# A change to a kernel

A Trainium2 kernel in raw Bass. Each change is traced through the code before it is run; then its result is given, and at the end why.

## The inputs

From the reference program:

~~~python
kernel_name = 'mk_xattn_ffn_d2_seqx_r8_961a6f'
~~~

The reference program's inputs, by name, type and shape:

~~~text
x: float32 [16, 128, 128]
ctx_1024: float32 [16, 128, 128]
fside_BxSxS2_0: float32 [16, 128, 128]
mask_BxSxS2_ik1: int32 [16, 128, 128]
L0_xattn_wq_k: float32 [128, 128]
L0_xattn_wq_b: float32 [128]
L0_xattn_wk_k: float32 [128, 128]
L0_xattn_wk_b: float32 [128]
L0_xattn_wv_k: float32 [128, 128]
L0_xattn_wv_b: float32 [128]
L0_xattn_wo_k: float32 [128, 128]
L0_xattn_wo_b: float32 [128]
L0_ffn_w_gate: float32 [512, 128]
L0_ffn_w_up: float32 [512, 128]
L0_ffn_w_down: float32 [128, 512]
L1_xattn_ln_gamma: float32 [128]
L1_xattn_ln_beta: float32 [128]
L1_xattn_w_q: float32 [128, 1024]
L1_xattn_w_kv: float32 [128, 2048]
L1_xattn_w_out: float32 [1024, 128]
L1_xattn_b_out: float32 [128]
L1_xattn_gate: float32 [1]
L1_ffn_router_w: float32 [8, 128]
L1_ffn_w_gate: float32 [8, 256, 128]
L1_ffn_w_up: float32 [8, 256, 128]
L1_ffn_w_down: float32 [8, 128, 256]
~~~

## The kernel

This version passes the check below. Parts that the changes do not touch are left out, as marked.

~~~python
from contextlib import ExitStack
import concourse.bass as bass
from concourse import mybir
F32 = mybir.dt.float32
F32R = mybir.dt.float32r
BF16 = mybir.dt.bfloat16
I32 = mybir.dt.int32
ALU = mybir.AluOpType
ACT = mybir.ActivationFunctionType
AX_X = mybir.AxisListType.X
P = 128
NB = 16
GB = 4
NG = NB // GB
T = GB * P
H = 16
D0 = P // H
D1 = 64
INNER1 = H * D1
C1 = INNER1 // P
HG = 4
NHG = H // HG
UNITS0 = GB * NHG
F0 = 512
CF = F0 // P
E = 8
# ... lines 27 to 33 left out
MAGIC = 12582912.0
# ... lines 35 to 37 left out
def heads_of(i):
    return [2 * (HG * (i // 2) + n) + i % 2 for n in range(HG)]
class Event:
    def __init__(self, sem, n):
        self.sem, self.n, self.made = sem, n, 0
    def at(self, g, k=1):
        return g * self.n + k
    def on(self, ins, by=1):
        self.made += by
        return ins.then_inc(self.sem, by)
class Ring:
    def __init__(self, banks, units, read_by):
        self.banks, self.usual, self.units, self.read_by = banks, banks, units, read_by
        self.at = {u: n for n, u in enumerate(units)}
        assert len(self.at) == len(units)
    def bank(self, unit):
        return self.banks[self.at[unit] % len(self.banks)]
    def more_banks(self, banks):
        self.banks = self.usual + banks
    def wait_free(self, pe, unit, g):
        n = self.at[unit] - len(self.banks)
        if n >= 0:
            event, k = self.read_by(self.units[n])
            pe.wait_ge(event.sem, event.at(g, k))
def attention_steps(u):
    return [("T", u)] + [("S", u + 2)] * (u + 2 < UNITS0) + [("O", u - 1)] * (u > 0)
ATTENTION_START = [("S", 0), ("S", 1)]
ALL_ATTENTION = ATTENTION_START + [s for u in range(UNITS0) for s in attention_steps(u)] + [("O", UNITS0 - 1)]
def chunk_steps(c, side):
# ... lines 67 to 75 stand in the diff
           + [("combine", 7), ("quant", 7), ("turn_quant", 1.5)]
           + [(("ffn", j, i), 2.7) for j in range(GB) for i in range(2)])
B_SLOTS = ([("norm", 4), ("norm_again", 3), ("norm_affine", 2), ("turn", 1.5), ("project", 5), ("chunk_start", 4)]
           + [(("chunk", c, side), 3.5) for c in range(C1) for side in range(2)]
# ... lines 80 to 83 left out
def merged(*sequences):
    out = []
    for n, (name, slots) in enumerate(sequences):
        total, at = sum(w for _, w in slots), 0
        for k, (slot, w) in enumerate(slots):
            out.append((at / total, n, k, name, slot))
            at += w
# ... lines 91 to 97 stand in the diff
    stack = ExitStack()
    with stack:
        def sb(name, shape, dt=F32):
            return stack.enter_context(nc.sbuf_tensor(name, shape, dt))
# ... lines 102 to 104 left out
        def event(name, n=1):
            events[name] = Event(sem(name), n)
            return events[name]
        def pair(name, n):
            return sb(name + "_hi", [P, n], F32R), sb(name + "_lo", [P, n], F32R)
        ident = sb("ident", [P, P])
        ident_b = sb("ident_b", [P, P], BF16)
# ... lines 112 to 118 stand in the diff
        w_slot = sb("w_slot", [P, SLOTS, 2, 3, P], F32R)
        fw_g, fw_u, fw_d = (sb(n, [P, F0], BF16) for n in ("fw_g", "fw_u", "fw_d"))
# ... lines 121 to 126 left out
        bv_b, bo_b, gamma_b, beta_b = (sb(n, [P, P]) for n in ("bv_b", "bo_b", "gamma_b", "beta_b"))
# ... lines 128 to 134 left out
        a_t = pair("a_t", T)
        a_c = pair("a_c", T)
        qk_3 = [sb("q_3", [P, 3, T], BF16), sb("k_3", [P, 3, T], BF16)]
# ... lines 138 to 153 stand in the diff
        mh, h127, s_down = (sb(n, [P, GB]) for n in ("mh", "h127", "s_down"))
        qx = sb("qx", [P, GB, P])
        qxT = sb("qxT", [P, T], BF16)
        hqT = [sb(f"hqT{i}", [P, CF * P], BF16) for i in range(2)]
# ... lines 158 to 161 left out
        b_t = pair("b_t", T)
# ... lines 163 to 166 left out
            "p (c m n) -> p c m n", c=2, m=3) for i in range(2)]
        v1 = sb("v1", [P, GB, H, D1])
# ... lines 169 to 176 stand in the diff
        above, same = sb("above", [P, GB, E, E]), sb("same", [P, GB, E, E])
        cr = sb("cr", [P, GB, E])
# ... lines 179 to 182 left out
        hp = [pair(f"hp{i}", T) for i in range(2)]
        acc = sb("acc", [P, T])
        xo = sb("xo", [P, GB, P])
        bank = [stack.enter_context(nc.psum_tensor(f"bank{i}", [P, 512], F32)) for i in range(8)]
        yT = acc
        chunks_dram = nc.dram_tensor("chunks_in_parts", [C1 + NCH, P, 6 * P], F32).ap()
        stacked_dram = [nc.dram_tensor(n, [H, TERMS, D0, T], BF16).ap() for n in ("q_stacked", "k_stacked")]
        x_in, ctx_in, gp_in, mask_in, ctxb_in, out_done = (
            event(n, k) for n, k in (("x_in", 16), ("ctx_in", 16), ("gp_in", 16), ("mask_in", 16),
# ... lines 192 to 204 stand in the diff
        a_hquant, a_hturned, a_hT, a_down, a_out = (
            event(n, GB) for n in ("a_hquant", "a_hturned", "a_hT", "a_down", "a_out"))
        b_var, b_rstd, b_normed = event("b_var", 3), event("b_rstd", 3), event("b_normed", 2)
        b_turned, b_hi, b_lo = event("b_turned", 4), event("b_hi", 2), event("b_lo", 2)
        b_chi, b_clo = event("b_chi"), event("b_clo")
# ... lines 210 to 218 stand in the diff
        b_g, b_u, b_tanh, b_gated, b_hidden, b_hhi, b_hlo, b_y = (
            event(n, NCH) for n in ("b_g", "b_u", "b_tanh", "b_gated", "b_hidden", "b_hhi", "b_hlo", "b_y"))
        b_cspread, b_cin, b_ycomb = event("b_cspread", E), event("b_cin", E), event("b_ycomb", E)
        b_acc, b_out = event("b_acc", E - 1), event("b_out")
        a_step, b_step = event("a_step", A_STEPS), event("b_step", B_STEPS)
        consts_in, small_in, f_in, hi_made, set_up, f_summed, f_total, s_set, group_met, round_hi, round_lo = (
            sem(n) for n in ("consts_in", "small_in", "f_in", "hi_made", "set_up", "f_summed",
# ... lines 226 to 233 stand in the diff
                return {"v": a_v, "wo": a_wo_read, "qxT": a_quantT}[u], 1
            kind, j = u[0], u[1]
            return {"S": a_exp, "T": a_gT_in, "g": a_gated, "u": a_hidden, "h": a_hT}[kind], j + 1
        def b_read(u):
            if u in ("xT", "x3T"):
                return b_lo, 1 + (u == "x3T")
            if u in ("x3", "lg", "cT", "fin"):
                return {"x3": b_x3, "lg": b_lshift, "cT": b_cT, "fin": b_out}[u], 1
# ... lines 242 to 248 stand in the diff
        for j in range(GB):
            ffn_units.append(("h", j))
            if j + 1 < GB:
                ffn_units += [("g", j + 1), ("u", j + 1)]
        expert_units = [("g", 0), ("u", 0)]
        for n in range(NCH):
            if n % CE == CE - 1:
# ... lines 256 to 266 stand in the diff
        over_tiles = lambda ap: ap.unsqueeze(1).to_broadcast([P, GB, ap.shape[1]])
        rows_of = lambda dram, g: dram[bass.ds(g * GB, GB)].rearrange("b s d -> s b d")
        of = lambda j, n=P: slice(j * n, (j + 1) * n)
        SMALL = [(wq, w_q), (wk, w_k), (wv, w_v), (wo, w_o), (routerT, w_r), (wv1, w_v1)]
        FFN = [(fwgT, fw_g), (fwuT, fw_u), (fwdT, fw_d)]
        small_at, at = [], 0
        for src in [w[0] for w in SMALL + FFN]:
# ... lines 274 to 311 left out
        def _(sp):
# ... lines 313 to 318 left out
            for dst, src in constants:
                sp.dma_start(dst, src).then_inc(consts_in, 16)
            for (src, _), dst in zip(SMALL, small_at):
                sp.dma_start(dst, src).then_inc(small_in, 16)
            for (src, _), dst in zip(FFN, f_at):
                sp.dma_start(dst, src).then_inc(f_in, 16)
# ... lines 325 to 353 left out
            def a(g, s):
# ... lines 355 to 359 left out
                elif s == "project":
# ... lines 361 to 365 left out
                    for n, dst in enumerate((q_st, k_st)):
                        for side in range(2):
                            src = stacked_dram[n].rearrange("(j s) c d t -> s (c d) j t", s=2)[side]
                            stack_in.on(sp.dma_start(dst[64 * side:64 * side + 64, :, :], src), 16)
            def next_chunk(g, n, ahead):
                i = C1 + n + SLOTS
                if i < C1 + NCH or ahead:
                    sp.wait_ge(b_y.sem, b_y.at(g, n + 1))
                    chunk(i % (C1 + NCH))
            def b(g, s):
                ahead = not is_group(g, NG - 1)
# ... lines 377 to 383 stand in the diff
                    for c in (C1 - 2, C1 - 1):
                        sp.wait_ge(b_wout.sem, b_wout.at(g, c + 1))
                        chunk(c + SLOTS)
# ... lines 387 to 396 left out
        def _(pe):
            mm = nc.tensor.matmul
# ... lines 399 to 405 left out
            def turn(dst, src):
                for j in range(GB):
                    last = nc.tensor.transpose(dst[:, of(j)], src[:, j, :], ident[:, :])
                return last
            pe.wait_ge(f_summed, 1)
            mm(bank[0][:, 0:3], ones[:, :], f_sum[:, :], start=True, stop=True).then_inc(f_total, 1)
            pe.wait_ge(set_up, SET_UP)
            def attend(g, steps):
                for kind, u in steps:
                    j, heads = u // NHG, heads_of(u % NHG)
                    if kind != "O":
                        ring_a.wait_free(pe, (kind, u), g)
                        dst = ring_a.bank((kind, u))
                    if kind == "S":
                        mm(dst[:, :].rearrange("p (h n) -> p h n", h=HG), ident_b[:, :],
                           neg[:, j:j + 1, :].to_broadcast([P, HG, P]), start=True, stop=False, skip_group_check=True)
                        for n, h in enumerate(heads):
                            rows, slot = slice(64 * (h % 2), 64 * (h % 2) + 64), h // 2
                            last = mm(dst[:, of(n)], q_st[rows, slot, of(j)], k_st[rows, slot, of(j)],
                                      start=False, stop=n == HG - 1, skip_group_check=True)
                        a_scored.on(last)
                    elif kind == "T":
                        pe.wait_ge(a_weighted.sem, a_weighted.at(g, u + 1))
# ... lines 429 to 439 stand in the diff
                pe.wait_ge(e.sem, e.at(g, 16 * (i // SLOTS + 1)))
            def chunk_step(g, s):
                kind, c = s[0], s[1]
                if kind not in "OW":
                    ring_b.wait_free(pe, s, g)
                    dst = ring_b.bank(s)
# ... lines 446 to 450 left out
                elif kind == "S":
                    h = c
                    c, half = h // 2, of(h % 2, D1)
                    pe.wait_ge(b_q.sem, b_q.at(g, c + 1))
                    pe.wait_ge(b_k.sem, b_k.at(g, c + 1))
                    for j in range(GB):
                        last = mm(dst[:, of(j)], q1T[c % 2][half, of(j)], k1T[c % 2][half, of(j)], start=True, stop=True)
# ... lines 458 to 476 stand in the diff
                                      start=c == 0, stop=c == C1 - 1))
            def a(g, s):
                if s == "turn":
                    pe.wait_ge(a_normed.sem, a_normed.at(g))
                    a_turned.on(turn(ring_a.bank("xT"), a_n))
                elif s == "project":
                    ring_a.wait_free(pe, "q", g)
                    pe.wait_ge(a_lo.sem, a_lo.at(g, 1))
                    a_projected.on(product(ring_a.bank("q")[:, :], cols(w_q, of(0)), cols(a_t, of(0, T))))
                    ring_a.wait_free(pe, "k", g)
                    pe.wait_ge(a_clo.sem, a_clo.at(g))
                    a_projected.on(product(ring_a.bank("k")[:, :], cols(w_k, of(0)), cols(a_c, of(0, T))))
                    ring_a.wait_free(pe, "v", g)
                    for j in range(GB):
                        last = product(ring_a.bank("v")[:, of(j)], cols(a_c, of(j)), cols(w_v, of(0)))
                    a_projected.on(last)
                elif s == "attend_start":
                    pe.wait_ge(stack_in.sem, stack_in.at(g, 4 * 16))
                    pe.wait_ge(a_masks.sem, a_masks.at(g))
                    pe.wait_ge(a_v.sem, a_v.at(g))
                    attend(g, ATTENTION_START)
                elif s[0] == "attend":
# ... lines 499 to 507 stand in the diff
                        last = product(ring_a.bank("wo")[:, of(j)], cols(a_t, of(j)), cols(w_o, of(0)))
                    a_wo_done.on(last)
                elif s == "turn_quant":
                    ring_a.wait_free(pe, "qxT", g)
                    pe.wait_ge(a_quant.sem, a_quant.at(g))
                    a_turned.on(turn(ring_a.bank("qxT"), qx))
                elif s[0] == "ffn":
                    def gate_up(j):
                        for n, w in (("g", fw_g), ("u", fw_u)):
                            ring_a.wait_free(pe, (n, j), g)
# ... lines 518 to 522 left out
                    elif s[2]:
                        ring_a.wait_free(pe, ("h", j), g)
                        pe.wait_ge(a_hquant.sem, a_hquant.at(g, j + 1))
                        for c in range(CF):
                            last = nc.tensor.transpose(ring_a.bank(("h", j))[:, of(c)], hid[j % 2][:, of(c)], ident[:, :])
                        a_hturned.on(last)
                        if j + 1 < GB:
                            gate_up(j + 1)
                        pe.wait_ge(a_hT.sem, a_hT.at(g, j + 1))
# ... lines 532 to 538 stand in the diff
                pe.wait_ge(b_hlo.sem, b_hlo.at(g, n + 1))
                if n % CE == 0 and n:
# ... lines 541 to 543 left out
            def b(g, s):
# ... lines 545 to 547 left out
                elif s == "project":
                    pe.wait_ge(b_lo.sem, b_lo.at(g, 1))
# ... lines 550 to 569 left out
                elif s == "turn_x3":
                    ring_b.wait_free(pe, "x3T", g)
# ... lines 572 to 574 left out
                    pe.wait_ge(b_lo.sem, b_lo.at(g, 2))
                    for j in range(GB):
                        last = product(ring_b.bank("lg")[:, of(j, E)], cols(b_t, of(j)), cols(w_r, of(0, E)))
                    b_logits.on(last)
                elif s[0] == "expert":
                    n = s[1]
                    def gate_up(n):
                        come(g, C1 + n)
                        for part, (kind, done) in enumerate((("g", b_g), ("u", b_u))):
                            ring_b.wait_free(pe, (kind, n), g)
                            done.on(product(ring_b.bank((kind, n))[:, :], weight(C1 + n, part), cols(b_t, of(0, T))))
                    e = n // CE
                    if s[2] == 0:
                        if n == 0:
# ... lines 589 to 591 left out
                            for j in range(GB):
                                last = nc.tensor.transpose(
# ... lines 594 to 612 left out
        def _(act):
            act.wait_ge(consts_in, 16 * N_CONSTANTS)
            act.wait_ge(small_in, 16 * len(SMALL))
            for (_, w), src in zip(SMALL, small_at):
                nc.scalar.copy(w[0][:, :], src).then_inc(hi_made, 1)
# ... lines 618 to 620 left out
            nc.scalar.mul(bq_s[:, :], bq_c[:, :], D0 ** -0.5).then_inc(set_up, 1)
            def set_up_round(r):
                act.wait_ge(round_come[r % 2], 16 * (r // 2 + 1))
                if r >= 2:
                    act.wait_ge(round_out[r % 2], 16 * (r // 2))
# ... lines 626 to 646 stand in the diff
                    act.wait_ge(b_summed.sem, b_summed.at(g, h - 1))
                b_pT_in.on(nc.scalar.copy(b_pT[h % 2][:, :], ring_b.bank(("T", h))[:, :]))
            def query(g, c):
# ... lines 650 to 659 stand in the diff
                    a_chi.on(nc.scalar.copy(a_c[0][:, :], ca[:, :]))
                elif s == "turn":
                    act.wait_ge(a_turned.sem, a_turned.at(g, 1))
# ... lines 663 to 670 left out
                        exp_a(g, u)
# ... lines 672 to 681 stand in the diff
                        act.wait_ge(a_gate_up.sem, a_gate_up.at(g, 2 * j + 1))
# ... lines 683 to 695 left out
            def b(g, s):
# ... lines 697 to 713 left out
                elif s[0] == "chunk":
                    c, side = s[1:]
                    h = 2 * c + side
                    turned_in_b(g, h)
                    if side and c + 2 < C1:
# ... lines 719 to 725 stand in the diff
                    act.wait_ge(b_wout.sem, b_wout.at(g, C1))
# ... lines 727 to 734 left out
                elif s[0] == "expert":
                    n = s[1]
                    def gate(n):
                        act.wait_ge(b_g.sem, b_g.at(g, n + 1))
                        if n >= 2:
                            act.wait_ge(b_gated.sem, b_gated.at(g, n - 1))
# ... lines 741 to 754 left out
                    else:
                        act.wait_ge(b_hidden.sem, b_hidden.at(g, n + 1))
# ... lines 757 to 761 left out
        def _(pool):
            def inverse_root(g, var, rstd, k, dst, src):
# ... lines 764 to 771 stand in the diff
                a_weighted.on(nc.gpsimd.tensor_tensor(
                    a_g[u % 2][:, :, :], a_p[u % 2][:, :, :], gp[:, j:j + 1, :].to_broadcast([P, HG, P]), ALU.mult))
# ... lines 774 to 784 left out
            def b(g, s):
                if s == "norm":
# ... lines 787 to 792 stand in the diff
                    n = s[1] if s != "finish" else NCH + 1
# ... lines 794 to 807 left out
        def _(dve):
            v = nc.vector
            tt, ts, stt = v.tensor_tensor, v.tensor_scalar, v.scalar_tensor_tensor
            steps_of = []
            def then(g, ins):
                step = steps_of[-1]
                step.on(ins)
                dve.wait_ge(step.sem, step.at(g, (step.made - 1) % step.n + 1))
# ... lines 816 to 821 stand in the diff
            v.tensor_copy(expert_sel[:, :], expert_sel_f[:, :]).then_inc(set_up, 1)
            for n, ((_, w), src) in enumerate(zip(SMALL, small_at)):
# ... lines 824 to 826 left out
            for n in range(3):
                last = v.tensor_reduce(f_sum[:, n:n + 1], f_at[n], AX_X, ALU.add, apply_absolute_value=True)
            last.then_inc(f_summed, 1)
            dve.wait_ge(f_total, 1)
            ts(f_mean[:, :], bank[0][:, 0:3], 1.0 / (P * F0), 1e-5, ALU.mult, ALU.max).then_inc(f_summed, 1)
            dve.wait_ge(f_summed, 2)
            v.reciprocal(f_inv[:, :], f_mean[:, :]).then_inc(f_summed, 1)
            ts(f_c[:, :], f_mean[:, :], 1.0 / 127.0, None, ALU.mult).then_inc(f_summed, 1)
            dve.wait_ge(f_summed, 4)
            ts(f_c[:, 0:1], f_c[:, 0:1], 0.5, None, ALU.mult)
            for step in range(3):
                for n, (_, w) in enumerate(FFN):
                    if step == 0:
                        last = ts(f_at[n], f_at[n], f_inv[:, n:n + 1], 1.0, ALU.mult, ALU.min)
                    elif step == 1:
                        last = ts(f_at[n], f_at[n], -1.0, MAGIC, ALU.max, ALU.add)
                    else:
                        last = ts(w[:, :], f_at[n], MAGIC, None, ALU.subtract)
                if step < 2:
                    last.then_inc(f_summed, 1)
                    dve.wait_ge(f_summed, 5 + step)
            def set_up_round(r):
                dve.wait_ge(round_hi, r + 1)
                tt(slots_of(r)[:, :, 1].rearrange("p c m n -> p c (m n)"),
                   round_in[r % 2][:, :, :, :].rearrange("p c m n -> p c (m n)"),
                   slots_of(r)[:, :, 0].rearrange("p c m n -> p c (m n)").bitcast(F32), ALU.subtract).then_inc(round_lo, 1)
            v.memset(f_sum[:, :], 0.0).then_inc(set_up, 1)
            def norm(g, dst, src, st, mv, ve, rs, xc, var, rstd, k, done):
# ... lines 855 to 857 left out
                for j in range(GB):
                    last = v.bn_aggr(mv[:, j, :], st[:, j, :])
                then(g, last)
                var.on(ts(ve[:, :], mv[:, :, 1], EPS, None, ALU.add))
# ... lines 862 to 870 stand in the diff
                then(g, v.tensor_copy(dst[1], rest))
                done(tt(dst[2], rest, dst[1], ALU.subtract))
            def maxima(g, u, scored, ring, done, nm):
                wait(g, scored, u + 1)
                done.on(v.tensor_reduce(nm[:, u % 4, :], tiles(ring.bank(("S", u))[:, :]), AX_X, ALU.max, negate=True))
            def max_a(g, u):
                maxima(g, u, a_scored, ring_a, a_max, a_nm)
            def max_b(g, h):
                maxima(g, h, b_scored, ring_b, b_max, b_nm)
            def turned_in_a(g, u):
                wait(g, a_gturned, u + 1)
# ... lines 882 to 896 stand in the diff
                    wait(g, x_in, 16)
                    norm(g, a_n, xa, a_st, a_mv, a_ve, a_rs, a_xc, a_var, a_rstd, 1, a_normed.on)
# ... lines 899 to 911 stand in the diff
                    for u in range(2):
                        max_a(g, u)
                elif s[0] == "attend":
                    u = s[1]
# ... lines 916 to 926 stand in the diff
                    then(g, tt(x1[:, :, :], x1[:, :, :], xa[:, :, :], ALU.add))
                elif s == "quant":
                    norm(g, a_n, x1, a_st, a_mv, a_ve, a_rs, a_xc, a_var, a_rstd, 2, lambda i: then(g, i))
# ... lines 930 to 940 left out
                elif s[0] == "ffn" and s[2] == 0:
                    j = s[1]
                    h = hid[j % 2]
                    wait(g, a_tanh, j + 1)
                    if j >= 2:
                        wait(g, a_hturned, j - 1)
                    a_gated.on(stt(h, th[j % 2], 1.0, ring_a.bank(("g", j))[:, :], ALU.add, ALU.mult))
                    wait(g, a_gated, j + 1)
                    wait(g, a_gate_up, 2 * j + 2)
                    if j == 0:
                        wait(g, a_scales)
                    a_hidden.on(stt(h, h, s_both[:, j:j + 1], ring_a.bank(("u", j))[:, :], ALU.mult, ALU.mult))
                    wait(g, a_hidden, j + 1)
# ... lines 954 to 965 left out
            def key(g, c):
# ... lines 967 to 981 stand in the diff
                    wait(g, a_out, GB)
                    then(g, v.tensor_copy(xb[:, :, :], x2[:, :, :]))
# ... lines 984 to 986 left out
                elif s == "norm_affine":
                    then(g, tt(b_n[:, :, :], b_n[:, :, :], over_tiles(gamma_b[:, :]), ALU.mult))
                    b_normed.on(tt(b_n[:, :, :], b_n[:, :, :], over_tiles(beta_b[:, :]), ALU.add))
# ... lines 990 to 996 stand in the diff
                    for h in range(2):
                        max_b(g, h)
                elif s[0] == "chunk":
                    c, side = s[1:]
                    h = 2 * c + side
                    if side and c + 2 < C1:
# ... lines 1003 to 1014 stand in the diff
                    b_x3.on(tt(x3[:, :, :], tiles(ring_b.bank("x3")[:, :]), xb[:, :, :], ALU.add))
                    wait(g, b_x3)
# ... lines 1017 to 1023 stand in the diff
                    then(g, v.tensor_reduce(red[:, :], logits, AX_X, ALU.max))
                    b_lshift.on(tt(lg[:, :, :], logits, spread(red[:, :], E), ALU.subtract))
                    wait(g, b_lexp)
# ... lines 1027 to 1043 left out
                elif (s[0] == "expert" and s[2] == 0) or s == "finish":
                    n = s[1] if s != "finish" else NCH + 1
                    if n < NCH:
                        h = hf[n % 2]
                        wait(g, b_tanh, n + 1)
                        if n >= 2:
                            wait(g, b_hlo, n - 1)
                        b_gated.on(stt(h, tg[n % 2], 1.0, ring_b.bank(("g", n))[:, :], ALU.add, ALU.mult))
                        wait(g, b_gated, n + 1)
                        wait(g, b_u, n + 1)
                        b_hidden.on(stt(h, h, 0.5, ring_b.bank(("u", n))[:, :], ALU.mult, ALU.mult))
                    e = (n - 1) // CE - 1
                    if n % CE == 1 and e >= 0:
                        wait(g, b_y, n - 1)
                        wait(g, b_cin, e + 1)
                        if e >= 3:
                            wait(g, b_acc, e - 2)
                        b_ycomb.on(tt(yc[e % 2] if e else acc[:, :], sums_b[:, :], c_b[e % 2], ALU.mult))
                    if s == "finish":
                        wait(g, b_turned, 4)
# ... lines 1064 to 1114 left out
~~~

## The check

Each version is built for the chip and then run in the instruction-level simulator with its race detector on. The run must end, and the outputs must be finite and agree with the reference within bounds. A version can fail by a data race, a semaphore race, a deadlock, NaN or inf, wrong values, a read of memory that it has not written, or a refusal by the build. The simulator fills memory that was never written with NaN and refuses most reads of bytes that still belong to an earlier tile.

## Change 1, to the kernel above

~~~diff
--- before.py
+++ after.py
@@ -67,9 +67,9 @@
     h = 2 * c + side
     ahead = c + 2 < C1
     return ([("T", h)] + [("Q", c + 2), ("K", c + 2)] * (side and ahead) + [("S", h + 2)] * (h + 2 < H)
-            + [("O", h - 1)] * (h > 0) + ([("A", c - 1)] * (c > 0) if side else [("W", c - 2)] * (c > 1)))
+            + [("O", h - 1)] * (h > 0) + [("W", c - 1)] * (side and c > 0))
 CHUNK_START = [("Q", 0), ("K", 0), ("Q", 1), ("K", 1), ("S", 0), ("S", 1)]
-CHUNK_END = [("O", H - 1), ("W", C1 - 2), ("A", C1 - 1), ("W", C1 - 1)]
+CHUNK_END = [("O", H - 1), ("W", C1 - 1)]
 ALL_CHUNKS = CHUNK_START + [s for c in range(C1) for side in range(2) for s in chunk_steps(c, side)] + CHUNK_END
 A_SLOTS = ([("norm", 2.5), ("turn", 2), ("project", 5), ("stack", 16), ("attend_start", 3)]
            + [(("attend", u), 3.4) for u in range(UNITS0)]
@@ -91,7 +91,7 @@
     return [(name, slot) for *_, name, slot in sorted(out, key=lambda o: o[:3])]
 N_CONSTANTS = 11
 SET_UP = 5
-A_STEPS, B_STEPS = 52, 42
+A_STEPS, B_STEPS = 48, 26
 def two_layers(nc, x, ctxT, gp_dram, mask, wq, bq, wk, bk, wv, bv, wo, bo, fwgT, fwuT, fwdT,
                gamma, beta, wv1, bout1, gate, routerT, chunks,
                identity, expert_selector, earlier, out):
@@ -112,7 +112,7 @@
         expert_sel = sb("expert_sel", [3 * E, E * P], BF16)
         lt = sb("lt", [P, E * E])
         ones = sb("ones", [P, P])
-        minus_half = sb("minus_half", [P, GB])
+        minus_half, minus_one = sb("minus_half", [P, GB]), sb("minus_one", [P, GB])
         w_q, w_k, w_v, w_o = (pair(n, P) for n in ("w_q", "w_k", "w_v", "w_o"))
         w_v1 = pair("w_v1", INNER1)
         w_r = pair("w_r", E)
@@ -138,16 +138,15 @@
         qk_r = sb("qk_r", [P, T])
         q_st = sb("q_st", [P, H // 2, T], BF16)
         k_st = sb("k_st", [P, H // 2, T], BF16)
-        va = sb("va", [P, GB, P])
-        a_nm, a_sum = sb("a_nm", [P, 4, HG]), sb("a_sum", [P, 2, H])
+        va = sb("va", [P, GB * NHG, HG, HG * D0])
+        zeros = sb("zeros", [P, P], BF16)
+        a_nm, a_sum = sb("a_nm", [P, 4, HG]), sb("a_sum", [P, 4, HG])
         a_p = [sb(f"a_p{i}", [P, HG, P]) for i in range(2)]
         a_g = [sb(f"a_g{i}", [P, HG, P]) for i in range(2)]
         a_gT = [sb(f"a_gT{i}", [P, HG * P]) for i in range(2)]
         flat = lambda b: b[:, :, :].rearrange("p h n -> p (h n)")
         qk_f = th = [flat(b) for b in a_p]
         hid = [flat(b) for b in a_g]
-        a_rd = sb("a_rd", [P, H])
-        att = sb("att", [P, GB, P])
         x1 = sb("x1", [P, GB, P])
         x2 = sb("x2", [P, GB, P])
         mx, s127, s_half, s_up, s_both = (sb(n, [P, GB]) for n in ("mx", "s127", "s_half", "s_up", "s_both"))
@@ -169,8 +168,6 @@
         b_nm, b_sum = sb("b_nm", [P, 4, GB]), sb("b_sum", [P, 4, GB])
         b_p = [sb(f"b_p{i}", [P, GB, P]) for i in range(2)]
         b_pT = [sb(f"b_pT{i}", [P, T]) for i in range(2)]
-        b_rd = sb("b_rd", [P, 4, GB])
-        att1 = [sb(f"att1_{i}", [P, GB, P]) for i in range(2)]
         x3 = sb("x3", [P, GB, P])
         lg, sel, cw = sb("lg", [P, GB, E]), sb("sel", [P, GB, E]), sb("cw", [P, GB, E])
         red, red2 = sb("red", [P, GB]), sb("red2", [P, GB])
@@ -192,13 +189,13 @@
                                      ("ctxb_in", 16), ("out_done", 16)))
         parts_out, stack_in = event("parts_out", 2 * 16 * TERMS), event("stack_in", 4 * 16)
         a_var, a_rstd, a_normed = event("a_var", 2), event("a_rstd", 2), event("a_normed")
-        a_turned, a_hi, a_lo = event("a_turned", 3), event("a_hi", 2), event("a_lo", 2)
+        a_turned, a_hi, a_lo = event("a_turned", 2), event("a_hi", 2), event("a_lo", 2)
         a_chi, a_clo = event("a_chi"), event("a_clo")
         a_projected, a_qk, a_split, a_v, a_masks = (
             event("a_projected", 3), event("a_qk", 2), event("a_split", 2), event("a_v"), event("a_masks"))
-        a_scored, a_max, a_exp, a_weighted, a_gturned, a_gT_in, a_summed = (
-            event(n, UNITS0) for n in ("a_scored", "a_max", "a_exp", "a_weighted", "a_gturned", "a_gT_in", "a_summed"))
-        a_attended, a_wo_done, a_wo_read = event("a_attended", GB), event("a_wo_done"), event("a_wo_read")
+        a_scored, a_max, a_exp, a_inverse, a_shared, a_weighted, a_gturned, a_gT_in, a_summed = (
+            event(n, UNITS0) for n in ("a_scored", "a_max", "a_exp", "a_inverse", "a_shared", "a_weighted", "a_gturned", "a_gT_in", "a_summed"))
+        a_wo_done, a_wo_read = event("a_wo_done"), event("a_wo_read")
         a_scales, a_quant, a_quantT = event("a_scales"), event("a_quant"), event("a_quantT")
         a_gate_up, a_tanh, a_gated, a_hidden = (event("a_gate_up", 2 * GB), event("a_tanh", GB),
                                                 event("a_gated", GB), event("a_hidden", GB))
@@ -210,9 +207,9 @@
         b_q_done, b_k_done, b_q, b_k = (event(n, C1) for n in ("b_q_done", "b_k_done", "b_q", "b_k"))
         w_come = [event(f"w_come{i}", 16 * (C1 + NCH) // SLOTS) for i in range(SLOTS)]
         b_v_done, b_v = event("b_v_done", 2 * GB), event("b_v", 2 * GB)
-        b_scored, b_max, b_exp, b_pturned, b_pT_in, b_summed, b_attended = (
-            event(n, H) for n in ("b_scored", "b_max", "b_exp", "b_pturned", "b_pT_in", "b_summed", "b_attended"))
-        b_aturned, b_ahi, b_alo, b_wout = (event(n, C1) for n in ("b_aturned", "b_ahi", "b_alo", "b_wout"))
+        b_scored, b_max, b_exp, b_inverse, b_shared, b_pturned, b_pT_in, b_summed = (
+            event(n, H) for n in ("b_scored", "b_max", "b_exp", "b_inverse", "b_shared", "b_pturned", "b_pT_in", "b_summed"))
+        b_ahi, b_alo, b_wout = (event(n, C1) for n in ("b_ahi", "b_alo", "b_wout"))
         b_gated_out, b_x3 = event("b_gated_out"), event("b_x3")
         b_logits, b_lshift, b_lexp, b_combine, b_cturned, b_cT = (
             event(n) for n in ("b_logits", "b_lshift", "b_lexp", "b_combine", "b_cturned", "b_cT"))
@@ -226,8 +223,8 @@
                              "f_total", "s_set", "group_met", "round_hi", "round_lo"))
         round_come, round_out = ([sem(f"{n}{i}") for i in range(2)] for n in ("round_come", "round_out"))
         def a_read(u):
-            if u in ("xT", "attT"):
-                return a_lo, 1 + (u == "attT")
+            if u == "xT":
+                return a_lo, 1
             if u in ("q", "k"):
                 return a_qk, 1 + (u == "k")
             if u in ("v", "wo", "qxT"):
@@ -242,7 +239,7 @@
             kind, j = u[0], u[1]
             if kind == "v":
                 return b_v, 2 * j + u[2] + 1
-            return {"S": b_exp, "T": b_pT_in, "Q": b_q, "K": b_k, "A": b_alo, "g": b_gated, "u": b_hidden,
+            return {"S": b_exp, "T": b_pT_in, "Q": b_q, "K": b_k, "g": b_gated, "u": b_hidden,
                     "c": b_cin}[kind], j + 1
         banked = [s for s in ALL_ATTENTION if s[0] != "O"]
         ffn_units = [("g", 0), ("u", 0)]
@@ -256,11 +253,11 @@
                 expert_units.append(("c", n // CE))
             if n + 1 < NCH:
                 expert_units += [("g", n + 1), ("u", n + 1)]
-        ring_a = Ring(bank[0:2], ["xT", "q", "k", "v"] + banked + ["attT", "wo", "qxT"] + ffn_units, a_read)
+        ring_a = Ring(bank[0:2], ["xT", "q", "k", "v"] + banked + ["wo", "qxT"] + ffn_units, a_read)
         chunk_units = [s for s in ALL_CHUNKS if s[0] not in "OW"]
         ring_b = Ring(bank[3:6], ["xT"] + [("v", j, n) for j in range(GB) for n in range(2)] + chunk_units
                       + ["x3", "x3T", "lg", "cT"] + expert_units + ["fin"], b_read)
-        values_a, values_b = bank[2][:, 0:P], bank[6][:, 0:GB * D1]
+        values_a, values_b = bank[2], bank[6]
         sums_b = bank[7]
         tiles = lambda ap: ap.rearrange("p (j n) -> p j n", n=P)
         spread = lambda ap, n: ap.unsqueeze(len(ap.shape)).to_broadcast(list(ap.shape) + [n])
@@ -377,7 +374,7 @@
                 if s == "turn_x3" and ahead:
                     sp.wait_ge(b_x3.sem, b_x3.at(g))
                     context(g + 1)
-                elif s[0] == "chunk" and s[1] >= 2 and s[2] == 1:
+                elif s[0] == "chunk" and s[1] >= 2 and s[2] == 0:
                     sp.wait_ge(b_wout.sem, b_wout.at(g, s[1] - 1))
                     chunk(s[1] - 2 + SLOTS)
                 elif s == "combine":
@@ -429,11 +426,13 @@
                         a_gturned.on(turn(dst, a_g[u % 2]))
                     else:
                         pe.wait_ge(a_gT_in.sem, a_gT_in.at(g, u + 1))
-                        if u % NHG == 0 and j:
-                            pe.wait_ge(a_attended.sem, a_attended.at(g, j))
-                        for n, h in enumerate(heads):
-                            last = mm(values_a[:, of(h, D0)], a_gT[u % 2][:, of(n)], va[:, j, of(h, D0)],
-                                      start=True, stop=True)
+                        if u % NHG == 0:
+                            mm(values_a[:, of(j)], zeros[:, :], ident_b[:, :], start=True, stop=False,
+                               skip_group_check=True)
+                        for n, h in sorted(enumerate(heads), key=lambda p: p[1] % HG):
+                            rows = of(h // HG, HG * D0)
+                            last = mm(values_a[rows, of(j)], va[:, j * NHG + h // HG, h % HG, :], a_gT[u % 2][:, of(n)],
+                                      start=False, stop=u % NHG == NHG - 1, skip_group_check=True)
                         a_summed.on(last)
             def come(g, i):
                 e = w_come[i % SLOTS]
@@ -458,19 +457,17 @@
                     b_scored.on(last)
                 elif kind == "T":
                     h = c
-                    pe.wait_ge(b_exp.sem, b_exp.at(g, h + 1))
+                    pe.wait_ge(b_shared.sem, b_shared.at(g, h + 1))
                     b_pturned.on(turn(dst, b_p[h % 2]))
                 elif kind == "O":
                     h = c
                     pe.wait_ge(b_pT_in.sem, b_pT_in.at(g, h + 1))
-                    if h:
-                        pe.wait_ge(b_attended.sem, b_attended.at(g, h))
+                    if h % 2 == 0 and h:
+                        pe.wait_ge(b_alo.sem, b_alo.at(g, h // 2))
                     for j in range(GB):
-                        last = mm(values_b[:, of(j, D1)], b_pT[h % 2][:, of(j)], v1[:, j, h, :], start=True, stop=True)
+                        last = mm(values_b[of(h % 2, D1), of(j)], v1[:, j, h, :], b_pT[h % 2][:, of(j)],
+                                  start=True, stop=True)
                     b_summed.on(last)
-                elif kind == "A":
-                    pe.wait_ge(b_attended.sem, b_attended.at(g, 2 * c + 2))
-                    b_aturned.on(turn(dst, att1[c % 2]))
                 else:
                     pe.wait_ge(b_alo.sem, b_alo.at(g, c + 1))
                     b_wout.on(product(sums_b[:, :], weight(c, 2), cols(hp[c % 2], of(0, T)),
@@ -499,9 +496,6 @@
                     attend(g, attention_steps(s[1]))
                 elif s == "combine":
                     attend(g, [("O", UNITS0 - 1)])
-                    ring_a.wait_free(pe, "attT", g)
-                    pe.wait_ge(a_attended.sem, a_attended.at(g, GB))
-                    a_turned.on(turn(ring_a.bank("attT"), att))
                     ring_a.wait_free(pe, "wo", g)
                     pe.wait_ge(a_lo.sem, a_lo.at(g, 2))
                     for j in range(GB):
@@ -532,7 +526,7 @@
                         if j:
                             pe.wait_ge(a_out.sem, a_out.at(g, j))
                         for c in range(CF):
-                            last = mm(values_a, hqT[j % 2][:, of(c)], fw_d[:, of(c)],
+                            last = mm(values_a[:, of(j)], hqT[j % 2][:, of(c)], fw_d[:, of(c)],
                                       start=c == 0, stop=c == CF - 1)
                         a_down.on(last)
             def down(g, n):
@@ -626,21 +620,20 @@
                 nc.scalar.copy(slots_of(r)[:, :, 0].rearrange("p c m n -> p c (m n)"),
                                round_in[r % 2][:, :, :, :].rearrange("p c m n -> p c (m n)")).then_inc(round_hi, 1)
             act.wait_ge(set_up, SET_UP)
-            def exponential(g, src, u, maxima, exp, p, nm, sums, read):
+            def exponential(g, src, u, maxima, exp, p, nm, total, read):
                 act.wait_ge(maxima.sem, maxima.at(g, u + 1))
                 if u >= 2:
                     act.wait_ge(read.sem, read.at(g, u - 1))
                 for n in range(4):
                     last = nc.scalar.activation(p[:, n, :], src[:, of(n)], ACT.Exp, bias=nm[:, n:n + 1],
-                                                accum_out=sums[n])
+                                                accum_out=total[:, n:n + 1])
                 exp.on(last)
             def exp_a(g, u):
-                j = u // NHG
                 exponential(g, ring_a.bank(("S", u)), u, a_max, a_exp, a_p[u % 2], a_nm[:, u % 4, :],
-                            [a_sum[:, j % 2, h:h + 1] for h in heads_of(u % NHG)], a_weighted)
+                            a_sum[:, u % 4, :], a_weighted)
             def exp_b(g, h):
                 exponential(g, ring_b.bank(("S", h)), h, b_max, b_exp, b_p[h % 2], b_nm[:, h % 4, :],
-                            [b_sum[:, h % 4, j:j + 1] for j in range(GB)], b_pturned)
+                            b_sum[:, h % 4, :], b_pturned)
             def turned_in_b(g, h):
                 act.wait_ge(b_pturned.sem, b_pturned.at(g, h + 1))
                 if h >= 2:
@@ -650,10 +643,10 @@
                 act.wait_ge(b_q_done.sem, b_q_done.at(g, c + 1))
                 b_q.on(nc.scalar.mul(q1T[c % 2], ring_b.bank(("Q", c))[:, :], D1 ** -0.5))
             def attended_hi(g, c):
-                act.wait_ge(b_aturned.sem, b_aturned.at(g, c + 1))
+                act.wait_ge(b_summed.sem, b_summed.at(g, 2 * c + 2))
                 if c >= 2:
                     act.wait_ge(b_wout.sem, b_wout.at(g, c - 1))
-                b_ahi.on(nc.scalar.copy(hp[c % 2][0][:, :], ring_b.bank(("A", c))[:, :]))
+                b_ahi.on(nc.scalar.copy(hp[c % 2][0][:, :], values_b[:, :]))
             def a(g, s):
                 if s == "norm":
                     act.wait_ge(ctx_in.sem, ctx_in.at(g, 16))
@@ -672,10 +665,10 @@
                 elif s[0] == "attend" and s[1] + 2 < UNITS0:
                     exp_a(g, s[1] + 2)
                 elif s == "combine":
+                    act.wait_ge(a_summed.sem, a_summed.at(g, UNITS0))
+                    a_hi.on(nc.scalar.copy(a_t[0][:, :], values_a[:, :]))
+                elif s == "turn_quant":
                     act.wait_ge(a_turned.sem, a_turned.at(g, 2))
-                    a_hi.on(nc.scalar.copy(a_t[0][:, :], ring_a.bank("attT")[:, :]))
-                elif s == "turn_quant":
-                    act.wait_ge(a_turned.sem, a_turned.at(g, 3))
                     a_quantT.on(nc.scalar.copy(qxT[:, :], ring_a.bank("qxT")[:, :]))
                 elif s[0] == "ffn":
                     def gate(j):
@@ -719,7 +712,7 @@
                         query(g, c + 2)
                     if h + 2 < H:
                         exp_b(g, h + 2)
-                    if side and c:
+                    if not side and c:
                         attended_hi(g, c - 1)
                 elif s == "combine":
                     attended_hi(g, C1 - 1)
@@ -764,8 +757,15 @@
                 pool.wait_ge(var.sem, var.at(g, k))
                 rstd.on(nc.gpsimd.tensor_tensor(dst[:, :], src[:, :], minus_half[:, :], ALU.pow))
             pool.wait_ge(set_up, SET_UP)
+            def share(g, u, exp, inverse, done, p, total):
+                total = total[:, u % 4, :]
+                pool.wait_ge(exp.sem, exp.at(g, u + 1))
+                inverse.on(nc.gpsimd.tensor_tensor(total, total, minus_one[:, :], ALU.pow))
+                pool.wait_ge(inverse.sem, inverse.at(g, u + 1))
+                done.on(nc.gpsimd.tensor_tensor(p[u % 2][:, :, :], p[u % 2][:, :, :], spread(total, P), ALU.mult))
             def weigh(g, u):
-                pool.wait_ge(a_exp.sem, a_exp.at(g, u + 1))
+                share(g, u, a_exp, a_inverse, a_shared, a_p, a_sum)
+                pool.wait_ge(a_shared.sem, a_shared.at(g, u + 1))
                 if u >= 2:
                     pool.wait_ge(a_gturned.sem, a_gturned.at(g, u - 1))
                 j = u // NHG
@@ -787,6 +787,11 @@
                     inverse_root(g, b_var, b_rstd, 1, b_rs, b_ve)
                 elif s == "norm_again":
                     inverse_root(g, b_var, b_rstd, 2, b_rs, b_ve)
+                elif s == "chunk_start":
+                    for h in range(2):
+                        share(g, h, b_exp, b_inverse, b_shared, b_p, b_sum)
+                elif s[0] == "chunk" and 2 * s[1] + s[2] + 2 < H:
+                    share(g, 2 * s[1] + s[2] + 2, b_exp, b_inverse, b_shared, b_p, b_sum)
                 elif s == "norm_x3":
                     inverse_root(g, b_var, b_rstd, 3, b_rs, b_ve)
                 elif (s[0] == "expert" and s[2]) or s == "finish":
@@ -816,6 +821,9 @@
             def wait(g, ev, k=1):
                 dve.wait_ge(ev.sem, ev.at(g, k))
             v.memset(ones[:, :], 1.0)
+            v.memset(zeros[:, :], 0.0)
+            v.memset(va[:, :, :, :], 0.0)
+            v.memset(minus_one[:, :], -1.0)
             v.memset(minus_half[:, :], -0.5).then_inc(set_up, 1)
             dve.wait_ge(consts_in, 16 * N_CONSTANTS)
             v.tensor_copy(ident_b[:, :], ident[:, :])
@@ -862,9 +870,9 @@
                 then(g, tt(xc[:, :, :], src[:, :, :], spread(mv[:, :, 0], P), ALU.subtract))
                 wait(g, rstd, k)
                 done(tt(dst[:, :, :], xc[:, :, :], spread(rs[:, :], P), ALU.mult))
-            def low(g, pair_, unit, ring, hi, lo, k):
+            def low(g, pair_, src, hi, lo, k):
                 wait(g, hi, k)
-                lo.on(tt(pair_[1][:, :], ring.bank(unit)[:, :], pair_[0][:, :].bitcast(F32), ALU.subtract))
+                lo.on(tt(pair_[1][:, :], src[:, :], pair_[0][:, :].bitcast(F32), ALU.subtract))
             def split3(g, dst, src, rest, done):
                 then(g, v.tensor_copy(dst[0], src))
                 then(g, tt(rest, src, dst[0], ALU.subtract))
@@ -882,15 +890,10 @@
                 if u >= 2:
                     wait(g, a_summed, u - 1)
                 a_gT_in.on(v.tensor_copy(a_gT[u % 2][:, :], ring_a.bank(("T", u))[:, :]))
-            def normalise_a(g, j):
-                wait(g, a_summed, (j + 1) * NHG)
-                then(g, v.reciprocal(a_rd[:, :], a_sum[:, j % 2, :]))
-                a_attended.on(tt(att[:, j, :].rearrange("p (h d) -> p h d", d=D0),
-                                 values_a.rearrange("p (h d) -> p h d", d=D0), spread(a_rd[:, :], D0), ALU.mult))
             def down_in_a(g, j):
                 then(g, ts(s_down[:, j:j + 1], mh[:, j:j + 1], f_c[:, 2:3], None, ALU.mult))
                 wait(g, a_down, j + 1)
-                a_out.on(stt(x2[:, j, :], values_a, s_down[:, j:j + 1], x1[:, j, :], ALU.mult, ALU.add))
+                a_out.on(stt(x2[:, j, :], values_a[:, of(j)], s_down[:, j:j + 1], x1[:, j, :], ALU.mult, ALU.add))
             def a(g, s):
                 steps_of.append(a_step)
                 if s == "norm":
@@ -899,13 +902,20 @@
                 elif s == "turn":
                     wait(g, a_chi)
                     a_clo.on(tt(a_c[1][:, :], ca[:, :], a_c[0][:, :].bitcast(F32), ALU.subtract))
-                    low(g, a_t, "xT", ring_a, a_hi, a_lo, 1)
+                    low(g, a_t, ring_a.bank("xT"), a_hi, a_lo, 1)
                 elif s == "project":
                     for n in range(2):
                         wait(g, a_qk, n + 1)
                         split3(g, [qk_3[n][:, c, :] for c in range(3)], qk_f[n], qk_r[:, :], a_split.on)
                     wait(g, a_projected, 3)
-                    a_v.on(tt(va[:, :, :], tiles(ring_a.bank("v")[:, :]), over_tiles(bv_b[:, :]), ALU.add))
+                    per_place = lambda ap: ap.rearrange("p (a n) -> p a n", n=HG * D0)
+                    for n in range(HG):
+                        columns = of(n, D0)
+                        for_all = per_place(bv_b[:, :])[:, :, columns].unsqueeze(1).to_broadcast([P, GB, NHG, D0])
+                        last = tt(va[:, :, n, columns].rearrange("p (j a) d -> p j a d", a=NHG),
+                                  per_place(ring_a.bank("v")[:, :])[:, :, columns].rearrange(
+                                      "p (j a) d -> p j a d", a=NHG), for_all, ALU.add)
+                    a_v.on(last)
                     wait(g, mask_in, 16)
                     a_masks.on(ts(neg[:, :, :], mk[:, :, :], MASKED, -MASKED, ALU.mult, ALU.add))
                 elif s == "attend_start":
@@ -916,11 +926,8 @@
                     turned_in_a(g, u)
                     if u + 2 < UNITS0:
                         max_a(g, u + 2)
-                    if u and u % NHG == 0:
-                        normalise_a(g, u // NHG - 1)
                 elif s == "combine":
-                    normalise_a(g, GB - 1)
-                    low(g, a_t, "attT", ring_a, a_hi, a_lo, 2)
+                    low(g, a_t, values_a, a_hi, a_lo, 2)
                     wait(g, a_wo_done)
                     a_wo_read.on(tt(x1[:, :, :], tiles(ring_a.bank("wo")[:, :]), over_tiles(bo_b[:, :]), ALU.add))
                     wait(g, a_wo_read)
@@ -967,15 +974,7 @@
                 wait(g, b_k_done, c + 1)
                 b_k.on(v.tensor_copy(k1T[c % 2], ring_b.bank(("K", c))[:, :]))
             def attended_lo(g, c):
-                wait(g, b_ahi, c + 1)
-                b_alo.on(tt(hp[c % 2][1][:, :], ring_b.bank(("A", c))[:, :], hp[c % 2][0][:, :].bitcast(F32),
-                            ALU.subtract))
-            def normalise_b(g, h):
-                wait(g, b_exp, h + 1)
-                then(g, v.reciprocal(b_rd[:, h % 4, :], b_sum[:, h % 4, :]))
-                wait(g, b_summed, h + 1)
-                b_attended.on(tt(att1[h // 2 % 2][:, :, of(h % 2, D1)],
-                                 values_b.rearrange("p (j d) -> p j d", d=D1), spread(b_rd[:, h % 4, :], D1), ALU.mult))
+                low(g, hp[c % 2], values_b, b_ahi, b_alo, c + 1)
             def b(g, s):
                 steps_of.append(b_step)
                 if s == "norm":
@@ -990,7 +989,7 @@
                 elif s == "turn":
                     wait(g, b_chi)
                     b_clo.on(tt(b_c[1][:, :], cb[:, :], b_c[0][:, :].bitcast(F32), ALU.subtract))
-                    low(g, b_t, "xT", ring_b, b_hi, b_lo, 1)
+                    low(g, b_t, ring_b.bank("xT"), b_hi, b_lo, 1)
                 elif s == "chunk_start":
                     for c in range(2):
                         key(g, c)
@@ -1003,12 +1002,9 @@
                         key(g, c + 2)
                     if h + 2 < H:
                         max_b(g, h + 2)
-                    if h:
-                        normalise_b(g, h - 1)
-                    if side and c:
+                    if not side and c:
                         attended_lo(g, c - 1)
                 elif s == "combine":
-                    normalise_b(g, H - 1)
                     attended_lo(g, C1 - 1)
                 elif s == "turn_out":
                     wait(g, b_turned, 2)
@@ -1017,7 +1013,7 @@
                 elif s == "norm_x3":
                     norm(g, b_n, x3, b_st, b_mv, b_ve, b_rs, b_xc, b_var, b_rstd, 3, b_normed.on)
                 elif s == "turn_x3":
-                    low(g, b_t, "x3T", ring_b, b_hi, b_lo, 2)
+                    low(g, b_t, ring_b.bank("x3T"), b_hi, b_lo, 2)
                 elif s == "route":
                     wait(g, b_logits)
                     logits = ring_b.bank("lg")[:, 0:GB * E].rearrange("p (j e) -> p j e", e=E)
~~~

### Trace

1. The diff, in order.
- `chunk_steps`, `CHUNK_END`: the "A" step goes; ("W", c - 1) moves to side 1.
- `A_STEPS, B_STEPS`: 52 to 48, 42 to 26.
- SBUF: new `minus_one`, `zeros`; `va` becomes [P, 16, 4, 32]; `a_sum` becomes [P, 4, 4]; `a_rd`, `att`, `b_rd`, `att1` go.
- Events: `a_turned` 3 to 2; `a_inverse`, `a_shared`, `b_inverse`, `b_shared` are new; `a_attended`, `b_attended`, `b_aturned` go.
- Rings: "attT" and "A" go. `values_a`, `values_b` become all of banks 2 and 6.
- SP: the chunk reload moves to side 0.
- PE: O steps write transposed results directly; layer A seeds them with a zero matmul.
- ACT and DVE read `values_a`/`values_b`; Pool gains `share`; DVE gains three memsets and four `tt` into `va`.

2. Counts of `then`. `normalise_a` held one `then` and ran GB = 4 times: 52 - 4 = 48. `normalise_b` held one and ran 16 times: 42 - 16 = 26. No added line calls `then`, so `step.at` still matches.

3. Space. `va` grows 2048 to 8192 bytes, `zeros` adds 256, `minus_one` 16. Removed: 64 from `a_sum`, 64 `a_rd`, 2048 `att`, 64 `b_rd`, 4096 `att1`. Net is +80 bytes per partition. The total cannot be formed, but the growth is tiny. Semaphores: four added, three removed.

4. Values of layer A: does `va` land under the index PE uses? DVE, n = 1: `columns` = 8:16. `per_place` of bank "v" is [P, 16, 32] with place a = 4j + h//4; columns 8:16 are head h with h % 4 = 1. The destination is `va[:, :, 1, 8:16]`, split to [P, 4, 4, 8]; the bias is [P, 4, 8] broadcast over j. All three operands are [P, 4, 4, 8]. PE reads `va[:, j * NHG + h // HG, h % HG, :]`, 32 columns, of which only 8(h%4) to 8(h%4)+8 are nonzero. The others come from `v.memset(va[:, :, :, :], 0.0)`, once, and no later write touches them. That memset precedes the `minus_half` memset carrying `set_up` on the FIFO DVE, and PE waits for `set_up`. Closed, for `zeros` as well.

5. Accumulation in bank 2. For u = 0, j = 0, the zero matmul has `start=True` on columns 0:128 and all rows: it clears the bank's bits and sets those of columns 0:128, writing zeros. Heads 0, 2, 4, 6 sort to 0, 4, 2, 6; rows 0:32, 32:64, 0:32, 32:64, each `start=False`, hence added. u = 1 gives 1, 3, 5, 7; u = 2 gives 8 to 14 even into rows 64:128; u = 3 the rest, with stop. Row 8h + d holds head h, which is the old transposed order of `att`. At u = 4 the second zero matmul clears every bit in the bank: does this lose tile 0? The Trainium skill's PSUM page says `first_mm` clears bits, not data, and tile 0 is complete by then. u = 12 does the same on columns 384:512. Values are right.

6. Are these operands legal? The stationary is fp32 [128, 32], the moving fp32 [128, 128], the output 32 partitions at 0, 32, 64 or 96. The skill's TensorE page allows output starts 0/32/64/96, with the start naming the column tile. The seed multiplies bf16 by bf16 and writes fp32, as the score bias matmul does. Whether the builder has a narrower check on start 96 is not printed; this remains a small doubt. In layer B `values_b[of(h % 2, D1), of(j)]` starts at 0 or 64 with 64 rows.

7. Bank 2 against its readers. ACT copies all of it after `a_summed` reaches 16; DVE's `low` waits `a_hi` 2; PE's "wo" waits `a_lo` 2, and only later do "ffn" matmuls write bank 2. Down j = 1 waits `a_out` 1, j = 3 waits 3, so PE never writes while DVE reads, even in other columns. Does the next group's first seed race the read behind `a_out` 4? DVE issues that read before the norm of g + 1, whose `a_normed` PE waits for in "turn", far ahead of O 0. Strict FIFO on DVE closes it.

8. `share`, layer A. u = 0: waits `a_exp` 1, raises `a_sum[:, 0, :]` [P, 4] to minus one with [P, 4] `minus_one`, waits `a_inverse` 1, multiplies `a_p[0]` by the [P, 4, 128] broadcast. `weigh` then waits `a_shared` 1. Could ACT's exp of u = 4 overwrite slot 0 early? It waits `a_weighted` 3, after share 0 on Pool and its waited semaphore. `a_p[0]` is rewritten at u = 2 only after `a_weighted` 1. Both in-place operations have identical input and output patterns, on SBUF.

9. `share`, layer B. `chunk_start` does h = 0, 1; slot h does h + 2; slot 13 does 15; slots 14, 15 do none. Sixteen in all. PE's T h waits `b_shared` h + 1, and exp of h + 2 waits `b_pturned` h + 1, so `b_p` is safe. Slot 0 of `b_sum` is reused at h = 4, behind T 2, hence behind `b_shared` 3.

10. Does the new order of B deadlock? Slot (0,0): T0, S2. Slot (1,0), h = 2: T2 needs `b_shared` 3 from slot 0; then S4, O1. ACT's `attended_hi(0)` waits `b_summed` 2, met by O1 in that slot; DVE's `attended_lo(0)` follows. Slot (1,1): T3, Q3, K3, S5, then O2 waits `b_alo` 1, already made, then W0 waits `b_alo` 1. Slot (7,1): O14 waits `b_alo` 7 from slot (7,0); W6. End: O15, `attended_hi(7)` on `b_summed` 16, W7 on `b_alo` 8. `hp[0]` at c = 2 waits `b_wout` 1, which W0 gave in slot (1,1). No cycle.

11. Bank 6. PE's O 2c + 2 waits `b_alo` c + 1, after both readers; O odd follows O even on PE and nobody reads until `b_summed` 2c + 2. The next group's O0 has no wait, but W7 waited `b_alo` 8. DVE reads after `b_ahi`, so ACT and DVE do not collide either.

12. Rings. Ring B without "A": K2 waits S2 (`b_exp` 3, ACT slot 0); S3 waits T1 (`b_pT_in` 2, first in ACT's slot 1); T3 waits S3 (`b_exp` 4, slot 1). x3 waits S15. Ring A: "wo" waits T14, "qxT" T15, `g` 0 waits "wo". Its length is now 50, so next "xT" takes the bank of ("u", 3), read before `a_hquant` 4, which PE waited for; "q" takes that of ("h", 3), whose `a_hT` 4 PE waited for. Uses of `more_banks` are left out.

13. SP reload: slot (2,0) waits `b_wout` 1, given by W0 in slot (1,1); slot (7,0) waits 6; "combine" waits 7 and 8. Each slot is reloaded after its last reader. `a_turned` now reaches 2: "turn", then "turn_quant", which ACT awaits as 2.

14. Weighing: normalising before the weighted sum equals dividing after it, so values agree to rounding. No race, cycle or unwritten read was found. The riskiest access is the column-tiled accumulation into bank 2, closed by the seed `mm(values_a[:, of(j)], zeros[:, :], ident_b[:, :], start=True, stop=False` and by `act.wait_ge(a_summed.sem, a_summed.at(g, UNITS0))`. The forecast is a pass, with a residual chance of a build refusal over start partition 96 or space.

Verdict before the run: it passes the check (chance of passing: 80 in 100).

### Result

The version passed the check.

## Why change 1 passed

A near version was refused by the build:

~~~text
AssertionError: tensor_tensor on nc.gpsimd: divide with in0 dt.float32, in1 dt.float32 and out dt.float32 has no Pool-engine datapath: with a floating-point out the Pool engine runs only pow, or add, subtract and mult on floating-point inputs (neuron-cc: NCC_IBIR766 "the Pool engine only supports pow/add/subtract/mult for float TensorTensor", or NCC_IXCG966 / NCC_IXCG083 when in0 is a 32- or 64-bit integer); use nc.vector.tensor_tensor
  line 286, in one_pass: a(n, slot)
  line 780, in a: weigh(g, u)
  line 765, in weigh: share(g, u, a_exp, a_shared, a_p, a_sum)
  line 762, in share: done.on(nc.gpsimd.tensor_tensor(p[u % 2][:, :, :], p[u % 2][:, :, :], spread(total[:, u % 4, :], P),
~~~

From that version to this one (the hunks that bear on the fault; 3 others are left out):

~~~diff
--- before.py
+++ after.py
@@ -113,5 +113,5 @@
         lt = sb("lt", [P, E * E])
         ones = sb("ones", [P, P])
-        minus_half = sb("minus_half", [P, GB])
+        minus_half, minus_one = sb("minus_half", [P, GB]), sb("minus_one", [P, GB])
         w_q, w_k, w_v, w_o = (pair(n, P) for n in ("w_q", "w_k", "w_v", "w_o"))
         w_v1 = pair("w_v1", INNER1)
@@ -758,10 +758,12 @@
                 rstd.on(nc.gpsimd.tensor_tensor(dst[:, :], src[:, :], minus_half[:, :], ALU.pow))
             pool.wait_ge(set_up, SET_UP)
-            def share(g, u, exp, done, p, total):
+            def share(g, u, exp, inverse, done, p, total):
+                total = total[:, u % 4, :]
                 pool.wait_ge(exp.sem, exp.at(g, u + 1))
-                done.on(nc.gpsimd.tensor_tensor(p[u % 2][:, :, :], p[u % 2][:, :, :], spread(total[:, u % 4, :], P),
-                                                ALU.divide))
+                inverse.on(nc.gpsimd.tensor_tensor(total, total, minus_one[:, :], ALU.pow))
+                pool.wait_ge(inverse.sem, inverse.at(g, u + 1))
+                done.on(nc.gpsimd.tensor_tensor(p[u % 2][:, :, :], p[u % 2][:, :, :], spread(total, P), ALU.mult))
             def weigh(g, u):
-                share(g, u, a_exp, a_shared, a_p, a_sum)
+                share(g, u, a_exp, a_inverse, a_shared, a_p, a_sum)
                 pool.wait_ge(a_shared.sem, a_shared.at(g, u + 1))
                 if u >= 2:
@@ -822,4 +824,5 @@
             v.memset(zeros[:, :], 0.0)
             v.memset(va[:, :, :, :], 0.0)
+            v.memset(minus_one[:, :], -1.0)
             v.memset(minus_half[:, :], -0.5).then_inc(set_up, 1)
             dve.wait_ge(consts_in, 16 * N_CONSTANTS)
~~~

The new normalisation could most easily have broken in its operator. `share` moves the softmax division from a DVE `reciprocal` to the Pool engine, and the near version wrote it as one `nc.gpsimd.tensor_tensor` with `ALU.divide` on `p[u % 2]` and the broadcast total.

The build refused that, met first through `weigh`. The message gives the rule: with a floating-point output Pool runs only pow, or add, subtract and mult on floating-point inputs. No program was made.

The passing version uses two permitted operators: `ALU.pow` with `minus_one`, then `ALU.mult` with `spread(total, P)`. `inverse_root` already ran pow on Pool with `minus_half`.

The split adds a dependency that one instruction did not have. `pool.wait_ge(inverse.sem, inverse.at(g, u + 1))` orders the pow's write before the multiply's read. The new operand is written by `v.memset(minus_one[:, :], -1.0)`, just before the DVE memset that increments `set_up`, and Pool waits for `set_up` before any `share`. Its [P, 4] shape matches `total`. Without that wait the version was not run.

On a chip. No chip run of this version is shown, and a pass in the simulator leaves that open.

The trace in hindsight. The forecast was right. Step 8 decided the synchronisation: it followed `a_exp`, `a_inverse`, `a_shared` and `a_weighted` through the slots. It tested patterns and memory but never asked whether Pool can run the operators, which is where the near version failed; the printed pow in `inverse_root` would have answered for one of them. Recounted: 52 - 4 = 48, 42 - 16 = 26, +80 bytes, ring A 50 units, sixteen shares in layer B. The result settles the doubts about space and about a build check on output partition 96. Step 6 left that check as a guess, and step 12 noted that uses of `more_banks` are left out.

To carry over. When arithmetic moves to the Pool engine, check each operator with its dtypes against what Pool runs: by the message, floating-point `tensor_tensor` output allows pow, add, subtract and mult, not divide. When one instruction becomes two, check the wait between them and the first write of the added operand.
